# A change to a kernel

A Trainium2 kernel in raw Bass. Each change is traced through the code before it is run; then its result is given, and at the end why.

## The inputs

From the reference program:

~~~python
kernel_name = 'mk_macaron_d2_jaxref_r8_6435d7'
~~~

The reference program's inputs, by name, type and shape:

~~~text
L0_attn_x: float32 [8, 256, 128]
L0_attn_Wq: float32 [4, 128, 128]
L0_attn_bq: float32 [4, 128]
L0_attn_Wk: float32 [4, 128, 128]
L0_attn_bk: float32 [4, 128]
L0_attn_Wv: float32 [4, 128, 128]
L0_attn_bv: float32 [4, 128]
L0_attn_Wo: float32 [4, 128, 128]
L0_attn_bo: float32 [4, 128]
L0_attn_ln1_s: float32 [4, 128]
L0_attn_ln1_b: float32 [4, 128]
L0_attn_W1: float32 [4, 128, 512]
L0_attn_b1: float32 [4, 512]
L0_attn_W2: float32 [4, 512, 128]
L0_attn_b2: float32 [4, 128]
L0_attn_ln2_s: float32 [4, 128]
L0_attn_ln2_b: float32 [4, 128]
L0_ffn_router_w: float32 [8, 128]
L0_ffn_experts_bias: float32 [8]
L0_ffn_w1: float32 [8, 128, 256]
L0_ffn_w3: float32 [8, 128, 256]
L0_ffn_w2: float32 [8, 256, 128]
L0_ffn_sw1: float32 [1, 128, 256]
L0_ffn_sw3: float32 [1, 128, 256]
L0_ffn_sw2: float32 [1, 256, 128]
L1_attn_W_attn: float32 [128, 384]
L1_attn_b_attn: float32 [384]
L1_attn_W_proj: float32 [128, 128]
L1_attn_b_proj: float32 [128]
L1_ffn_gate_w: float32 [8, 128]
L1_ffn_w1: float32 [8, 128, 512]
L1_ffn_w2: float32 [8, 512, 128]
~~~

## The kernel

This version passes the check below. Parts that the changes do not touch are left out, as marked.

~~~python
from contextlib import ExitStack
import concourse.bass as bass
from concourse import mybir
F32 = mybir.dt.float32
F32R = mybir.dt.float32r
BF16 = mybir.dt.bfloat16
U32 = mybir.dt.uint32
ALU = mybir.AluOpType
ACT = mybir.ActivationFunctionType
AX = mybir.AxisListType
P = 128
SEQS, SEQ = 8, 256
TOK = SEQS * SEQ
TB = 512
NTB = TOK // TB
TILES = TOK // P
TPB = TB // P
SPB = TB // SEQ
EXP = 8
H0 = 256
HT0 = H0 // P
W0 = 2 * H0 + HT0 * P
UNITS0 = (EXP + 1) * HT0
F1 = 512
FT = F1 // P
CAP = 2 * SEQ // EXP
NBLK = 4
HEADS, HD = 16, 8
HG = 4
EPS_OUT, EPS_IN, EPS_Z = 1e-5, 1e-6, 1e-6
# ... lines 31 to 36 stand in the diff
NPB = COL_B1 + FT
COL_BA = NBLK * NPB
COL_BP = COL_BA + 3
COL_RW = COL_BP + 1
COL_GW = COL_RW + EXP
NPAR = COL_GW + EXP
# ... lines 43 to 53 left out
LN_FFN0, LN_FFN0B, LN_FFN1, LN_ATTN1, LN_FFN1B = range(5)
BANK_XC, BANK_VAR = 4, 2
LN, LN_EXP = "natural_log", "natural_log_exp_and_others"
# ... lines 57 to 67 left out
WB = 4 * P + 2 * F1
# ... lines 69 to 73 left out
class Steps:
    def __init__(self, eng, sem):
        self.eng, self.sem, self.base, self.n = eng, sem, 0, 0
    def did(self, ins):
        self.n += 1
        ins.then_inc(self.sem, 1)
        return self.base + self.n
    def wait(self, mark=None):
        self.eng.wait_ge(self.sem, self.base + self.n if mark is None else mark)
    def enter(self, i, per):
        self.start = self.base + self.n
        self.base, self.n, self.per = self.start + i * per, 0, per
    def leave(self, count):
        assert self.n == self.per, (self.n, self.per)
        self.base, self.n = self.start + count * self.per, 0
def mm3(pe, out, w_hi, w_lo, x_hi, x_lo, start=True, stop=True):
    pe.matmul(out, w_hi, x_hi, start=start, stop=False)
    pe.matmul(out, w_hi, x_lo, start=False, stop=False)
    return pe.matmul(out, w_lo, x_hi, start=False, stop=stop)
def f32(ap):
    return ap.bitcast(F32)
def macaron(nc, a, const, out):
    es = ExitStack()
    with es:
        def sem(name):
            return es.enter_context(nc.semaphore(name))
# ... lines 100 to 115 left out
        xr = sb("xr", [P, TOK])
# ... lines 117 to 119 left out
        par = sb("par", [P, NPAR])
        ident = sb("ident", [P, P])
        centre = sb("centre", [P, P])
        mean_w = sb("mean_w", [P, P])
        ident_b = sb("ident_b", [P, P], BF16)
        bias_e = sb("bias_e", [P, EXP])
        iota_e = sb("iota_e", [P, EXP])
# ... lines 127 to 135 left out
        w0_raw = Region(sb.at)("w0_raw", [P, EXP + 1, W0])
        hid = sb("hid", [P, FT, TB])
        wb = Region(sb.at)("wb", [P, NBLK, WB])
        hid_hi = sb("hid_hi", [P, FT, TB], F32R)
        hid_lo = sb("hid_lo", [P, FT, TB], F32R)
        we_raw = sb("we_raw", [P, 2, 2 * F1])
        h1 = Region(sb.at)
        h1_start = sb.at
        w0_hi = h1("w0_hi", [P, EXP + 1, W0], F32R)
        w0_lo = h1("w0_lo", [P, EXP + 1, W0], F32R)
        lg = h1("lg", [P, TILES, EXP])
        mx = h1("mx", [P, TILES, 8])
        ix = h1("ix", [P, TILES, 8], U32)
# ... lines 149 to 167 stand in the diff
        fh = ff("fh", [P, RING0, TB], F32R)
        fl = ff("fl", [P, RING0, TB], F32R)
        at = Region(h1.at)
        res = at("res", [P, TOK])
# ... lines 172 to 223 left out
        mneg = aa("mneg", [P, TPB, 2, HEADS])
# ... lines 225 to 227 left out
        yo = aa("yo", [P, TPB, P])
        yoT_hi = aa("yoT_hi", [P, TB], F32R)
        yoT_lo = aa("yoT_lo", [P, TB], F32R)
        cmask = aa("cmask", [P, 2, TB], BF16)
        ft_ = Region(max(fe.at, aa.at))
# ... lines 233 to 240 stand in the diff
            return t[:, tb * TB:(tb + 1) * TB] if isinstance(tb, int) else t[:, bass.ds(tb * TB, TB)]
        def at_(i):
# ... lines 243 to 245 left out
        w0_loaded = [sem(f"w0_loaded{e}") for e in range(3)]
        wb_loaded = sem("wb_loaded")
        a0_in = sem("a0_in")
        a0_matmul = [sem(f"a0_matmul{t}") for t in range(NTB)]
        a0_square = [sem(f"a0_square{t}") for t in range(NTB)]
        a0_scalar = [sem(f"a0_scalar{t}") for t in range(NTB)]
        a0_vector = [sem(f"a0_vector{t}") for t in range(NTB)]
# ... lines 253 to 259 stand in the diff
        y_done = sem("y_done")
# ... lines 261 to 275 stand in the diff
        we_hi_done = sem("we_hi_done")
        we_ready = [sem(f"we_ready{n}") for n in range(2)]
# ... lines 278 to 299 left out
        def _(sp):
            xf = a["L0_attn_x"].rearrange("s t d -> (s t) d")
# ... lines 302 to 307 stand in the diff
                         a["L0_attn_b1"].rearrange("i (t p) -> t i p", p=P)).then_inc(par_loaded, 16)
            sp.dma_start(prow[COL_BA:COL_BA + 3, :],
                         a["L1_attn_b_attn"].rearrange("(t p) -> t p", p=P)).then_inc(par_loaded, 16)
            sp.dma_start(prow[COL_BP:COL_BP + 1, :],
                         a["L1_attn_b_proj"].rearrange("(t p) -> t p", p=P)).then_inc(par_loaded, 16)
# ... lines 313 to 341 stand in the diff
                        sp.wait_ge(we_ready[1], call * EXP + e - 1)
                    sp.dma_start(we_raw[:, slot, 0:F1], a["L1_ffn_w1"][at_(e)].rearrange("a p n -> (a p) n")).then_inc(we_loaded[slot], 16)
                    sp.dma_start(we_raw[:, slot, F1:].rearrange("p (t n) -> p t n", t=FT),
                                 a["L1_ffn_w2"][at_(e)].rearrange("a (t p) n -> p (a t) n", p=P)).then_inc(we_loaded[slot], 16)
                if call == 0:
# ... lines 347 to 352 stand in the diff
            load_experts(0)
            sp.dma_start(wa_raw[:, 0:3 * P], a["L1_attn_W_attn"]).then_inc(wa_loaded, 16)
            sp.dma_start(wa_raw[:, 3 * P:], a["L1_attn_W_proj"]).then_inc(wa_loaded, 16)
            sp.dma_start(rope[:], const).then_inc(wa_loaded, 16)
            with sp.Fori(0, NTB) as tb:
                for s in range(SPB):
                    w = slice(s * SEQ, (s + 1) * SEQ)
                    sp.wait_ge(mT_done, tb * SPB + s + 1)
                    for h in range(2):
                        for g in range(4):
                            r, m = 32 * g + ROW_MAX + h, h * HEADS + g * HG
                            sp.dma_start(f32(stk[r:r + 1, 0, :, w]), f32(mT[m:m + HG, w])).then_inc(m_placed, 16)
            load_experts(1)
            of = out.rearrange("s t d -> (s t) d")
            for t in range(NTB):
                sp.wait_ge(out_copied, t + 1)
# ... lines 369 to 375 stand in the diff
                def xc(tb):
                    pe.wait_ge(ln_in, u0 + tb + 1)
                    for t, what, value in busy:
                        if t == tb:
                            pe.wait_ge(what, value)
                    pe.matmul(ps[:, BANK_XC + tb, :], centre[:], src(tb), start=True, stop=True).then_inc(xc_ready, 1)
                def var(tb):
                    pe.wait_ge(sq_ready, u0 + tb + 1)
                    if tb >= 2:
                        pe.wait_ge(log_done, u0 + tb - 1)
                    pe.matmul(ps[:, BANK_VAR + tb % 2, :], mean_w[:], ln_sq[:, tb, :],
                              start=True, stop=True).then_inc(var_ready, 1)
                def rest(made=0):
                    if made == 0:
                        xc(0)
                        made = 1
                    for tb in range(made, NTB):
                        xc(tb)
                        var(tb - made)
                    for tb in range(NTB - made, NTB):
                        var(tb)
                return xc, rest
# ... lines 398 to 449 stand in the diff
                pe.wait_ge(wb_loaded, 16 * (5 + NBLK))
                pe.wait_ge(a0_in, NTB)
                def centred(t, bank, n, b):
                    if b < 0:
                        pe.wait_ge(a0_in, t + 1)
                        src = blk(xr, t)
                    else:
                        pe.wait_ge(a0_vector[t], V0(f"res{n}", b))
                        src = blk(res, t)
                    pe.matmul(ps[:, bank, :], centre[:], src, start=True, stop=True).then_inc(a0_matmul[t], 1)
# ... lines 460 to 468 left out
                def up(t, bank, b, k):
                    pe.wait_ge(a0_vector[t], V0("z1", b))
                    pe.matmul(ps[:, bank, :], wb[:, b, (4 + k) * P:(5 + k) * P], blk(z, t),
                              start=True, stop=True).then_inc(a0_matmul[t], 1)
# ... lines 473 to 578 left out
                    def up(k):
                        s, ft = divmod(k, FT)
                        if ft == 0:
                            pe.wait_ge(we_ready[0], E0 + 2 * p + s + 1)
                        pe.wait_ge(gelu_done, F0 + 2 * FT * p + k + 1)
                        w = slice(ft * P, (ft + 1) * P)
                        x = slice(s * TB, (s + 1) * TB) if isinstance(p, int) else bass.ds(p * (2 * TB) + s * TB, TB)
                        mm3(pe, ps[:, k % FT, :], we_hi[:, s, w], we_lo[:, s, w], xg_hi[:, x], xg_lo[:, x]).then_inc(h_ready, 1)
# ... lines 587 to 629 left out
            def attn1():
# ... lines 631 to 652 left out
                def block_(tb, first):
# ... lines 654 to 686 left out
                    def outputs(s):
# ... lines 688 to 690 left out
                        for hg in range(HG):
                            for g in range(4):
                                h = 4 * hg + g
                                lo = hg % 2 * SEQ
# ... lines 695 to 742 left out
            pe.wait_ge(ident_ready, 1)
# ... lines 744 to 762 stand in the diff
            ffn1(1, LN_FFN1B)
            for t in range(NTB):
                pe.wait_ge(ln_in, NTB * (LN_FFN1B + 1) + t + 1)
                for q in range(TPB):
                    ins = pe.transpose(ps[:, t, q * P:(q + 1) * P], xr[:, t * TB + q * P:t * TB + (q + 1) * P], ident[:])
                ins.then_inc(outT_ready, 1)
        @block.scalar
        def _(act):
            own = Steps(act, act_step)
            def norm_parts(u0, which, scale=None, shift=None):
                def sq(tb):
                    act.wait_ge(xc_ready, u0 + tb + 1)
                    act.activation(ln_sq[:, tb, :], ps[:, BANK_XC + tb, :], ACT.Square).then_inc(sq_ready, 1)
                def log(tb):
                    act.wait_ge(var_ready, u0 + tb + 1)
                    act.activation(ln_rs[:, tb, :], ps[:, BANK_VAR + tb % 2, :], ACT.Ln, bias=eps[:, which:which + 1]).then_inc(log_done, 1)
                def exp(tb):
                    act.activation(ln_rs[:, tb, :], ln_rs[:, tb, :], ACT.Exp, scale=-0.5).then_inc(rs_ready, 1)
                def high(tb):
                    act.wait_ge(y_done, u0 + tb + 1)
                    if scale is None:
# ... lines 784 to 791 stand in the diff
                    for tb in range(made, NTB):
                        sq(tb)
                        log(tb - made)
                    for tb in range(NTB - made, NTB):
                        log(tb)
                    act.preload_act_table_set(LN_EXP)
                    act.wait_ge(log_done, u0 + NTB)
                    exp(0)
                    for tb in range(1, NTB):
                        exp(tb)
# ... lines 802 to 835 stand in the diff
                    return par[:, COL[name] * NBLK + b:COL[name] * NBLK + b + 1]
# ... lines 837 to 839 left out
                def root(t, n, b):
                    act.wait_ge(a0_matmul[t], M0(f"var{n}", b))
                    which = 0 if b < 0 else 1
                    act.activation(ln_rs[:, t, :], ps[:, A0_VAR, :], ACT.Ln, bias=eps[:, which:which + 1]).then_inc(a0_scalar[t], 1)
                    act.wait_ge(a0_scalar[t], S0(f"ln{n}", b))
                    act.activation(ln_rs[:, t, :], ln_rs[:, t, :], ACT.Exp, scale=-0.5).then_inc(a0_scalar[t], 1)
# ... lines 846 to 910 left out
                def split_high(e, slot, n):
                    if n == 0:
                        if call > 0 or not isinstance(e, int) or e > 0:
                            act.wait_ge(h_ready, F0 + FT * (e - 1))
                    else:
                        act.wait_ge(hw2_done, F0 + FT * e)
                    act.wait_ge(we_loaded[slot], (call * EXP + e + 2 - slot) * 16)
                    w = slice(n * F1, (n + 1) * F1)
                    act.copy(we_hi[:, slot, w], we_raw[:, slot, w]).then_inc(we_hi_done, 1)
# ... lines 920 to 1002 left out
                last_high(NTB - 1)
# ... lines 1004 to 1017 stand in the diff
            ffn0(1, LN_FFN0B)
            layer_norm(NTB * LN_FFN1, 0)
            ffn1(0, LN_FFN1)
            attn1()
            layer_norm(NTB * LN_FFN1B, 0)
            ffn1(1, LN_FFN1B)
            for t in range(NTB):
                act.wait_ge(outT_ready, t + 1)
                act.copy(z[:, t * TB:(t + 1) * TB], ps[:, t, :]).then_inc(out_copied, 1)
        @block.vector
        def _(dve):
            own = Steps(dve, dve_step)
            def halves(hi, lo, src):
                own.did(dve.tensor_copy(hi, src))
                own.wait()
                return dve.tensor_tensor(lo, src, f32(hi), ALU.subtract)
            def layer_norm(u0, scale=None, shift=None):
                def normal(tb):
                    dve.wait_ge(rs_ready, u0 + tb + 1)
                    y = blk(z, tb) if scale is None else ln_y[:, tb % 2, :]
                    dve.tensor_tensor(y, ps[:, BANK_XC + tb, :], ln_rs[:, tb, :], ALU.mult).then_inc(y_done, 1)
                    dve.wait_ge(y_done, u0 + tb + 1)
                    if scale is not None:
                        own.did(dve.tensor_scalar(blk(z, tb), y, scale, shift, ALU.mult, ALU.add))
                def low(tb):
                    dve.wait_ge(zh_done, u0 + tb + 1)
                    if scale is not None:
                        own.wait(last[tb])
                    dve.tensor_tensor(blk(z_lo, tb), blk(z, tb), f32(blk(z_hi, tb)), ALU.subtract).then_inc(z_ready, 1)
                last = []
                for tb in range(NTB):
                    normal(tb)
                    last.append(own.base + own.n)
                    if tb >= 1:
# ... lines 1052 to 1113 stand in the diff
                    return par[:, COL[name] * NBLK + b:COL[name] * NBLK + b + 1]
                def normal1(t, b):
                    dve.wait_ge(a0_scalar[t], S0("exp1", b))
                    dve.tensor_tensor(blk(z, t), ps[:, A0_XC1, :], ln_rs[:, t, :], ALU.mult).then_inc(a0_vector[t], 1)
                    dve.wait_ge(a0_vector[t], V0("y1", b))
                    dve.tensor_scalar(blk(z, t), blk(z, t), column("ln1_s", b), column("ln1_b", b),
                                      ALU.mult, ALU.add).then_inc(a0_vector[t], 1)
                def refine(t, b):
                    which = 0 if b < 0 else 1
# ... lines 1123 to 1310 left out
                def places(n):
                    if n >= 2:
                        dve.wait_ge(scat_ready, n0 + n - 1)
                    for q in range(TPB):
                        ins = dve.tensor_scalar(oht[:, n % 2, q, :], iota_t[:], icol[:, n, q:q + 1], None, ALU.is_equal)
                        if q < TPB - 1:
                            own.did(ins)
                    ins.then_inc(oht_done, 1)
                def add(tb):
                    dve.wait_ge(scat_ready, n0 + SPB * (tb + 1))
                    dve.tensor_tensor(blk(xr, tb), ps[:, 6 + tb % 2, :], blk(xr, tb), ALU.add).then_inc(ln_in, 1)
# ... lines 1322 to 1330 left out
            def attn1():
# ... lines 1332 to 1351 left out
                def block_(tb, first):
# ... lines 1353 to 1397 left out
                    dve.sem_inc(half_free["b"], 1)
# ... lines 1399 to 1403 left out
                    block_(i + 1, False)
                own.leave(NTB - 1)
# ... lines 1406 to 1432 stand in the diff
            layer_norm(NTB * LN_FFN0B)
            ffn0(1, LN_FFN0B)
            layer_norm(NTB * LN_FFN1)
            ffn1(0, LN_FFN1)
            attn1()
            layer_norm(NTB * LN_FFN1B)
            ffn1(1, LN_FFN1B)
        @block.gpsimd
        def _(pool):
            own = Steps(pool, pool_step)
            own.did(pool.memset(ident[:], 0.0))
            own.wait()
            pool.affine_select(out=ident[:], in_=ident[:], pattern=[[-1, P]], compare_op=ALU.not_equal,
                               fill=1.0, base=0, channel_multiplier=1).then_inc(ident_ready, 1)
            own.did(pool.memset(mean_w[:], 1.0 / P))
            own.did(pool.memset(ones_row[:], 1.0))
            for n, v in enumerate((EPS_OUT, EPS_IN, EPS_Z)):
# ... lines 1450 to 1461 stand in the diff
            own.did(pool.affine_select(out=m88[:], in_=m88[:], pattern=[[-EXP, SEQS], [-1, EXP]],
                                       compare_op=ALU.not_equal, fill=1.0, base=0, channel_multiplier=1))
            own.did(pool.affine_select(out=nsel[:], in_=nsel[:], pattern=[[-EXP, SEQS], [0, P]],
                                       compare_op=ALU.is_ge, fill=0.0, base=0, channel_multiplier=1))
            own.wait()
            own.did(pool.affine_select(out=nsel[:], in_=nsel[:], pattern=[[EXP, SEQS], [0, P]],
                                       compare_op=ALU.is_ge, fill=0.0, base=EXP - 1, channel_multiplier=-1))
            own.did(pool.iota(iota_e[:], pattern=[[1, EXP]], base=0, channel_multiplier=0, allow_small_or_imprecise_dtypes=True))
            own.did(pool.iota(iota_p[:], pattern=[[P, 2]], base=0, channel_multiplier=1, allow_small_or_imprecise_dtypes=True))
# ... lines 1471 to 1479 stand in the diff
                    pool.wait_ge(fhi_done, U + n + 1)
# ... lines 1481 to 1486 stand in the diff
                        w = slice(n * F1, (n + 1) * F1)
                        pool.wait_ge(we_hi_done, (call * EXP + e) * 2 + n + 1)
                        pool.tensor_tensor(we_lo[:, slot, w], we_raw[:, slot, w], f32(we_hi[:, slot, w]), ALU.subtract).then_inc(we_ready[n], 1)
# ... lines 1490 to 1492 left out
                for n in range(SEQS):
                    pool.wait_ge(yh_done, call * SEQS + n + 1)
                    pool.tensor_tensor(y_lo[:, n % 4, :, :], ysc[:, n % 4, :, :], f32(y_hi[:, n % 4, :, :]), ALU.subtract).then_inc(ys_done, 1)
            def attn1_masks():
# ... lines 1497 to 1500 left out
                for n, (sign, width, base) in enumerate(((-1, P, 0), (-1, SEQ, P))):
                    own.did(pool.affine_select(out=cmask[:, n, :], in_=cmask[:, n, :], pattern=[[0, TB // width], [sign, width]],
                                               compare_op=ALU.is_ge, fill=NEG, base=base, channel_multiplier=-sign))
# ... lines 1504 to 1510 left out
            def attn1():
                with pool.Fori(0, NTB) as tb:
                    for s in range(SPB):
                        for n, k in enumerate((0, 2, 1)):
# ... lines 1515 to 1517 left out
                            pool.affine_select(out=e, in_=e, pattern=[[0, 4], [0, 4 if k == 2 else 2], [1, P]],
                                               compare_op=ALU.is_ge, fill=0.0, base=0, channel_multiplier=-1).then_inc(causal_done, 1)
# ... lines 1520 to 1574 left out
~~~

## The check

Each version is built for the chip and then run in the instruction-level simulator with its race detector on. The run must end, and the outputs must be finite and agree with the reference within bounds. A version can fail by a data race, a semaphore race, a deadlock, NaN or inf, wrong values, a read of memory that it has not written, or a refusal by the build. The simulator fills memory that was never written with NaN and refuses most reads of bytes that still belong to an earlier tile.

## Change 1, to the kernel above

~~~diff
--- before.py
+++ after.py
@@ -31,6 +31,9 @@
 NEG = -1e30
 LAG0, RING0 = 4, 6
 ALL0 = NTB * UNITS0
+SHARED0 = NTB * HT0
+CW_RING = 4
+ROUTED0 = NTB * EXP
 PAR_NAMES = ["bq", "bk", "bv", "bo", "ln1_s", "ln1_b", "b2", "ln2_s", "ln2_b"]
 COL = {n: k for k, n in enumerate(PAR_NAMES)}
 COL_B1 = len(PAR_NAMES)
@@ -149,19 +152,16 @@
         ixf = h1("ixf", [P, TILES, 2])
         pr = h1("pr", [P, 2, TILES])
         e21 = h1("e21", [P, TILES])
-        den = h1("den", [P, TILES])
         oh1 = h1("oh1", [P, TILES, EXP])
         oh2 = h1("oh2", [P, TILES, EXP])
-        cw2 = h1("cw2", [P, TILES, 2, EXP])
-        cw_r = h1("cw_r", [P, TILES, EXP], F32R)
-        cwT = h1("cwT", [2 * EXP, TOK], F32R)
-        sel16 = h1("sel16", [2 * EXP, EXP, P], F32R)
+        cwc = h1("cwc", [P, EXP, TILES])
+        cwT = h1("cwT", [P, P])
+        cwb = h1("cwb", [P, CW_RING, TB])
         fd = Region(h1.at)
         x_tok = fd("x_tok", [P, TILES, P])
         prow = fd("prow", [NPAR, P])
         ones_row = fd("ones_row", [1, P])
         be_row = fd("be_row", [1, EXP])
-        sel16_f = fd("sel16_f", [2 * EXP, EXP, P])
         ff = Region(h1.at)
         fs = ff("fs", [P, 2, TB])
         fp = ff("fp", [P, RING0, TB])
@@ -233,8 +233,19 @@
         wa_raw = ft_("wa_raw", [P, 4 * P])
         rope = ft_("rope", [P, HG * P + 3])
         ps = es.enter_context(nc.psum_tensor("ps", [P, 8, TB], F32))
-        OUT0, CW0 = (4, 5), (6, 7)
+        OUT0 = (4, 5, 6, 7)
+        LG_BANK, CW_BANK = OUT0[0], OUT0[3]
+        cw_dram = nc.dram_tensor("cw_spread", [EXP, TOK], F32, kind="Internal").ap()
+        def unit0(n):
+            if n < SHARED0:
+                return n // HT0, 0, n % HT0
+            tb, k = divmod(n - SHARED0, EXP * HT0)
+            return tb, 1 + k // HT0, k % HT0
+        def last0(tb):
+            return SHARED0 + (tb + 1) * EXP * HT0 - 1
+        LAST0 = [last0(tb) for tb in range(NTB)]
         LAG1 = 3
+        XT_BANKS = (0, 1, 6, 7)
         A0_WO, A0_XC2, A0_VAR, A0_K, A0_Q, A0_V, A0_XC1 = range(7)
         A0_UP = (A0_XC1, 7, A0_K, A0_Q)
         def blk(t, tb):
@@ -253,7 +264,7 @@
         ident_ready, const_ready = sem("ident_ready"), sem("const_ready")
         pool_step, act_step, dve_step = sem("pool_step"), sem("act_step"), sem("dve_step")
         xT_ready = sem("xT_ready")
-        par_ready = sem("par_ready")
+        par_ready, centre_ready = sem("par_ready"), sem("centre_ready")
         ln_in = sem("ln_in")
         xc_ready, sq_ready = sem("xc_ready"), sem("sq_ready")
         var_ready, rs_ready = sem("var_ready"), sem("rs_ready")
@@ -261,15 +272,15 @@
         log_done = sem("log_done")
         zh_done = sem("zh_done")
         z_ready = sem("z_ready")
-        w0_hi_ready, w0_ready = sem("w0_hi_ready"), sem("w0_ready")
+        w0_hi_ready, w0_split, w0_low = sem("w0_hi_ready"), sem("w0_split"), sem("w0_low")
         lg_ready, e21_ready, e21_in = sem("lg_ready"), sem("e21_ready"), sem("e21_in")
         cw_ready, cwT_ps, cwT_ready = sem("cw_ready"), sem("cwT_ps"), sem("cwT_ready")
+        cw_stored, cw_spread = sem("cw_stored"), [sem(f"cw_spread{n}") for n in range(CW_RING)]
         gu_ready, silu_done = sem("gu_ready"), sem("silu_done")
         prod_done = sem("prod_done")
         fhi_done, flo_done = sem("fhi_done"), sem("flo_done")
         w2_done = sem("w2_done")
         weighed = sem("weighed")
-        cwp_ready = sem("cwp_ready")
         h_ready = sem("h_ready")
         gelu_done, hl_done, hw2_done = sem("gelu_done"), sem("hl_done"), sem("hw2_done")
         we_loaded = [sem(f"we_loaded{n}") for n in range(2)]
@@ -302,6 +313,10 @@
             for t in range(NTB):
                 sp.dma_start(x_tok[:, t * TPB:(t + 1) * TPB, :],
                              xf[t * TB:(t + 1) * TB, :].rearrange("(q p) d -> p q d", p=P)).then_inc(x_loaded[t], 16)
+            sp.dma_start(w0_raw[:, 0, 0:H0], a["L0_ffn_sw1"][0]).then_inc(w0_loaded[0], 16)
+            sp.dma_start(w0_raw[:, 0, H0:2 * H0], a["L0_ffn_sw3"][0]).then_inc(w0_loaded[0], 16)
+            sp.dma_start(w0_raw[:, 0, 2 * H0:W0].rearrange("p (t d) -> p t d", t=HT0),
+                         a["L0_ffn_sw2"][0].rearrange("(t p) d -> p t d", p=P)).then_inc(w0_loaded[0], 16)
             for k, name in enumerate(PAR_NAMES):
                 sp.dma_start(prow[k * NBLK:(k + 1) * NBLK, :], a["L0_attn_" + name]).then_inc(par_loaded, 16)
             sp.dma_start(prow[COL_B1 * NBLK:NPB * NBLK, :],
@@ -313,29 +328,41 @@
             sp.dma_start(prow[COL_RW:COL_RW + EXP, :], a["L0_ffn_router_w"]).then_inc(par_loaded, 16)
             sp.dma_start(prow[COL_GW:COL_GW + EXP, :], a["L1_ffn_gate_w"]).then_inc(par_loaded, 16)
             sp.dma_start(be_row[:], a["L0_ffn_experts_bias"].rearrange("(a e) -> a e", a=1)).then_inc(par_loaded, 16)
-            for g in range(3):
-                if g == 0:
-                    sp.dma_start(w0_raw[:, 0, 0:H0], a["L0_ffn_sw1"][0]).then_inc(w0_loaded[g], 16)
-                    sp.dma_start(w0_raw[:, 0, H0:2 * H0], a["L0_ffn_sw3"][0]).then_inc(w0_loaded[g], 16)
-                    sp.dma_start(w0_raw[:, 0, 2 * H0:W0].rearrange("p (t d) -> p t d", t=HT0),
-                                 a["L0_ffn_sw2"][0].rearrange("(t p) d -> p t d", p=P)).then_inc(w0_loaded[g], 16)
+            for g, lo, hi in ((1, 0, 4), (2, 4, 8)):
+                sp.dma_start(w0_raw[:, 1 + lo:1 + hi, 0:H0],
+                             a["L0_ffn_w1"][lo:hi].rearrange("e p h -> p e h")).then_inc(w0_loaded[g], 16)
+                sp.dma_start(w0_raw[:, 1 + lo:1 + hi, H0:2 * H0],
+                             a["L0_ffn_w3"][lo:hi].rearrange("e p h -> p e h")).then_inc(w0_loaded[g], 16)
+                for t in range(HT0):
+                    sp.dma_start(w0_raw[:, 1 + lo:1 + hi, 2 * H0 + t * P:2 * H0 + (t + 1) * P],
+                                 a["L0_ffn_w2"][lo:hi, t * P:(t + 1) * P, :].rearrange("e p d -> p e d"),
+                                 ).then_inc(w0_loaded[g], 16)
+            def load_blocks(k):
+                if k == 0:
+                    sp.wait_ge(w0_split, 5)
+                    sp.wait_ge(w0_low, 4)
+                if k < 4:
+                    sp.dma_start(wb[:, :, k * P:(k + 1) * P],
+                                 a["L0_attn_" + ("Wq", "Wk", "Wv", "Wo")[k]].rearrange("i p n -> p i n")).then_inc(wb_loaded, 16)
+                elif k == 4:
+                    sp.dma_start(wb[:, :, 4 * P:4 * P + F1], a["L0_attn_W1"].rearrange("i p n -> p i n")).then_inc(wb_loaded, 16)
                 else:
-                    lo, hi = (0, 4) if g == 1 else (4, 8)
-                    sp.dma_start(w0_raw[:, 1 + lo:1 + hi, 0:H0],
-                                 a["L0_ffn_w1"][lo:hi].rearrange("e p h -> p e h")).then_inc(w0_loaded[g], 16)
-                    sp.dma_start(w0_raw[:, 1 + lo:1 + hi, H0:2 * H0],
-                                 a["L0_ffn_w3"][lo:hi].rearrange("e p h -> p e h")).then_inc(w0_loaded[g], 16)
-                    for t in range(HT0):
-                        sp.dma_start(w0_raw[:, 1 + lo:1 + hi, 2 * H0 + t * P:2 * H0 + (t + 1) * P],
-                                     a["L0_ffn_w2"][lo:hi, t * P:(t + 1) * P, :].rearrange("e p d -> p e d"),
-                                     ).then_inc(w0_loaded[g], 16)
-            sp.wait_ge(w0_ready, 3)
-            for n, w in enumerate(("Wq", "Wk", "Wv", "Wo")):
-                sp.dma_start(wb[:, :, n * P:(n + 1) * P], a["L0_attn_" + w].rearrange("i p n -> p i n")).then_inc(wb_loaded, 16)
-            sp.dma_start(wb[:, :, 4 * P:4 * P + F1], a["L0_attn_W1"].rearrange("i p n -> p i n")).then_inc(wb_loaded, 16)
-            for i in range(NBLK):
-                sp.dma_start(wb[:, i, 4 * P + F1:].rearrange("p (t n) -> p t n", t=FT),
-                             a["L0_attn_W2"][i].rearrange("(t p) n -> p t n", p=P)).then_inc(wb_loaded, 16)
+                    i = k - 5
+                    sp.dma_start(wb[:, i, 4 * P + F1:].rearrange("p (t n) -> p t n", t=FT),
+                                 a["L0_attn_W2"][i].rearrange("(t p) n -> p t n", p=P)).then_inc(wb_loaded, 16)
+            def spread_weights(call):
+                sp.wait_ge(cwT_ready, call + 1)
+                sp.dma_start(cw_dram.rearrange("e (t p) -> (e t) p", p=P), cwT[:]).then_inc(cw_stored, 16)
+                sp.wait_ge(cw_stored, 16 * (call + 1))
+                for x in range(ROUTED0):
+                    tb, e = divmod(x, EXP)
+                    if x >= CW_RING:
+                        sp.wait_ge(weighed, (call * ROUTED0 + x - CW_RING + 1) * HT0)
+                    sp.dma_start(cwb[:, x % CW_RING, :], cw_dram[e:e + 1, tb * TB:(tb + 1) * TB].broadcast_to([P, TB]),
+                                 ).then_inc(cw_spread[x % CW_RING], 16)
+                    if call == 0 and EXP <= x < EXP + 5 + NBLK:
+                        load_blocks(x - EXP)
+            spread_weights(0)
             def load_experts(call):
                 def load(e, slot, first):
                     if not first:
@@ -347,6 +374,8 @@
                     sp.wait_ge(z_ready, NTB * LN_FFN0B + NTB)
                 for e in range(2):
                     load(e, e, call == 0)
+                if call == 0:
+                    spread_weights(1)
                 with sp.Fori(1, EXP // 2) as pair:
                     for slot in range(2):
                         load(pair * 2 + slot, slot, False)
@@ -369,7 +398,7 @@
                 sp.dma_start(of[t * TB:(t + 1) * TB, :].rearrange("(q p) d -> p q d", p=P),
                              z[:, t * TB:(t + 1) * TB].rearrange("p (q d) -> p q d", q=TPB)).then_inc(out_stored, 16)
             sp.wait_ge(out_stored, 16 * NTB)
-        W0_LOTS = [(0, 1, 3), (1, 5, 4), (5, 9, 4)]
+        W0_LOADS, W0_EARLY, W0_LATE = (3, 4, 4), (4, 5, 6, 7), (6, 8, 10, 12)
         @block.tensor
         def _(pe):
             def norm_parts(u0, src, busy=()):
@@ -398,52 +427,48 @@
             def layer_norm(u0, src, busy=()):
                 norm_parts(u0, src, busy)[1]()
             def ffn0(call, ln):
-                u0 = NTB * ln
-                for t in range(TILES):
-                    pe.wait_ge(z_ready, u0 + t // TPB + 1)
-                    ins = pe.matmul(ps[:, 3, t * EXP:(t + 1) * EXP], z[:, t * P:(t + 1) * P],
-                                    par[:, COL_RW:COL_RW + EXP], start=True, stop=True)
-                ins.then_inc(lg_ready, 1)
-                pe.wait_ge(cw_ready, call + 1)
-                for t in range(TILES):
-                    ins = pe.transpose(ps[0:2 * EXP, t // TPB, t % TPB * P:(t % TPB + 1) * P],
-                                       cw2[:, t, :, :].rearrange("p a e -> p (a e)"), ident[:])
-                    if t % TPB == TPB - 1:
-                        ins.then_inc(cwT_ps, 1)
-                pe.wait_ge(cwT_ready, NTB * (call + 1))
-                pe.wait_ge(w0_ready, len(W0_LOTS))
-                U, X, W = call * ALL0, call * NTB * EXP, call * NTB * EXP * HT0
-                out_done, o0 = (a0_in, 0) if call == 0 else (ln_in, NTB * (ln + 1))
+                u0, U = NTB * ln, call * ALL0
+                def logits(tb):
+                    pe.wait_ge(z_ready, u0 + tb + 1)
+                    for t in range(tb * TPB, (tb + 1) * TPB):
+                        ins = pe.matmul(ps[:, LG_BANK, t * EXP:(t + 1) * EXP], z[:, t * P:(t + 1) * P],
+                                        par[:, COL_RW:COL_RW + EXP], start=True, stop=True)
+                    if tb == NTB - 1:
+                        ins.then_inc(lg_ready, 1)
+                def weights():
+                    pe.wait_ge(cw_ready, call + 1)
+                    pe.transpose(ps[:, CW_BANK, 0:P], cwc[:].rearrange("p e t -> p (e t)"), ident[:]).then_inc(cwT_ps, 1)
                 def up(n):
-                    tb, k = divmod(n, UNITS0)
-                    e, j = divmod(k, HT0)
+                    tb, e, j = unit0(n)
                     if n >= 2:
                         pe.wait_ge(prod_done, U + n - 1)
+                    if call == 0 and j == 0 and (e > 0 or n == 0) and tb == 0:
+                        if e <= 4:
+                            pe.wait_ge(w0_split, e + 1)
+                        else:
+                            pe.wait_ge(w0_low, e - 4)
                     for b, c in ((0, 0), (2, H0)):
                         w = slice(c + j * P, c + (j + 1) * P)
                         ins = mm3(pe, ps[:, b + n % 2, :], w0_hi[:, e, w], w0_lo[:, e, w], blk(z_hi, tb), blk(z_lo, tb))
                     ins.then_inc(gu_ready, 1)
-                def weights(tb, e):
-                    x = tb * EXP + e - 1
-                    if x >= 2:
-                        pe.wait_ge(weighed, W + HT0 * (x - 1))
-                    pe.matmul(ps[:, CW0[x % 2], :], sel16[:, e - 1, :], blk(cwT, tb), start=True, stop=True).then_inc(cwp_ready, 1)
                 def down(n):
-                    tb, k = divmod(n, UNITS0)
-                    e, j = divmod(k, HT0)
+                    tb, e, j = unit0(n)
                     pe.wait_ge(flo_done, U + n + 1)
-                    if k == 0 and tb >= 2:
-                        pe.wait_ge(out_done, o0 + tb - 1)
+                    if n == SHARED0 - HT0:
+                        pe.wait_ge(cwT_ready, call + 1)
                     w = slice(2 * H0 + j * P, 2 * H0 + (j + 1) * P)
-                    mm3(pe, ps[:, OUT0[tb % 2], :], w0_hi[:, e, w], w0_lo[:, e, w], fh[:, n % RING0, :], fl[:, n % RING0, :],
-                        start=(k == 0), stop=(k == UNITS0 - 1)).then_inc(w2_done, 1)
-                for n in range(ALL0):
-                    tb, k = divmod(n, UNITS0)
-                    if k >= HT0 and k % HT0 == 0:
-                        weights(tb, k // HT0)
+                    mm3(pe, ps[:, OUT0[tb], :], w0_hi[:, e, w], w0_lo[:, e, w], fh[:, n % RING0, :], fl[:, n % RING0, :],
+                        start=(e == 0 and j == 0), stop=(e == EXP and j == HT0 - 1)).then_inc(w2_done, 1)
+                logits(0)
+                up(0)
+                for tb in range(1, NTB):
+                    logits(tb)
+                for n in range(1, ALL0):
                     up(n)
                     if n >= LAG0:
                         down(n - LAG0)
+                    if n == LAG0 + 1:
+                        weights()
                 for n in range(ALL0 - LAG0, ALL0):
                     down(n)
             def attn0():
@@ -744,19 +769,20 @@
             for t in range(NTB):
                 pe.wait_ge(x_loaded[t], 16)
                 for q in range(TPB):
-                    ins = pe.transpose(ps[:, t, q * P:(q + 1) * P], x_tok[:, t * TPB + q, :], ident[:])
+                    ins = pe.transpose(ps[:, XT_BANKS[t], q * P:(q + 1) * P], x_tok[:, t * TPB + q, :], ident[:])
                 ins.then_inc(xT_ready, 1)
+            pe.wait_ge(const_ready, 1)
+            pe.wait_ge(centre_ready, 1)
+            layer_norm(NTB * LN_FFN0, lambda tb: blk(xr, tb))
             pe.wait_ge(par_loaded, 16 * (len(PAR_NAMES) + 6))
-            pe.wait_ge(const_ready, 1)
-            pe.transpose(ps[:, 7, 0:NPAR], prow[:], ident[0:NPAR, 0:NPAR])
-            pe.matmul(ps[:, 7, P:P + EXP], ones_row[:], be_row[:], start=True, stop=True).then_inc(par_ready, 1)
+            pe.transpose(ps[:, XT_BANKS[0], 0:NPAR], prow[:], ident[0:NPAR, 0:NPAR])
+            pe.matmul(ps[:, XT_BANKS[0], P:P + EXP], ones_row[:], be_row[:], start=True, stop=True).then_inc(par_ready, 1)
             pe.wait_ge(par_ready, 2)
-            layer_norm(NTB * LN_FFN0, lambda tb: blk(xr, tb))
             ffn0(0, LN_FFN0)
             attn0()
             layer_norm(NTB * LN_FFN0B, lambda tb: blk(xr, tb))
             ffn0(1, LN_FFN0B)
-            layer_norm(NTB * LN_FFN1, lambda tb: blk(xr, tb), [(0, ln_in, NTB * (LN_FFN1 + 1))])
+            layer_norm(NTB * LN_FFN1, lambda tb: blk(xr, tb))
             ffn1(0, LN_FFN1)
             attn1()
             layer_norm(NTB * LN_FFN1B, lambda tb: blk(xr, tb), [(0, half_free["b"], 1 + NTB * PER_HALF["b"])])
@@ -784,8 +810,9 @@
                         act.copy(blk(z_hi, tb), blk(z, tb)).then_inc(zh_done, 1)
                     else:
                         act.activation(blk(z_hi, tb), ln_y[:, tb % 2, :], ACT.Identity, scale=scale, bias=shift).then_inc(zh_done, 1)
-                def rest(made=0):
-                    act.preload_act_table_set(LN)
+                def rest(made=0, loaded=False):
+                    if not loaded:
+                        act.preload_act_table_set(LN)
                     if made == 0:
                         sq(0)
                         made = 1
@@ -802,34 +829,43 @@
                         high(tb - 1)
                     high(NTB - 1)
                 return sq, rest
-            def layer_norm(u0, which):
-                norm_parts(u0, which)[1]()
+            def layer_norm(u0, which, loaded=False):
+                norm_parts(u0, which)[1](0, loaded)
             def ffn0(call, ln):
-                act.wait_ge(e21_in, call + 1)
-                act.activation(e21[:], e21[:], ACT.Exp).then_inc(e21_ready, 1)
-                for t in range(NTB):
-                    act.wait_ge(cwT_ps, call * NTB + t + 1)
-                    act.copy(cwT[:, t * TB:(t + 1) * TB], ps[0:2 * EXP, t, :]).then_inc(cwT_ready, 1)
+                U, W = call * ALL0, call * (ALL0 - SHARED0)
                 act.preload_act_table_set("silu_and_others")
-                U = call * ALL0
                 def gate(n):
                     act.wait_ge(gu_ready, U + n + 1)
                     if n >= 2:
                         act.wait_ge(prod_done, U + n - 1)
                     act.activation(fs[:, n % 2, :], ps[:, n % 2, :], ACT.Silu).then_inc(silu_done, 1)
                 def high(n):
-                    tb, k = divmod(n, UNITS0)
-                    if k < HT0:
+                    if n < SHARED0:
                         act.wait_ge(prod_done, U + n + 1)
                     else:
-                        act.wait_ge(weighed, (call * NTB + tb) * EXP * HT0 + k - HT0 + 1)
+                        act.wait_ge(weighed, W + n - SHARED0 + 1)
                     if n >= RING0:
                         act.wait_ge(w2_done, U + n - RING0 + 1)
                     act.copy(fh[:, n % RING0, :], fp[:, n % RING0, :]).then_inc(fhi_done, 1)
+                def weigh_two():
+                    act.wait_ge(e21_in, call + 1)
+                    act.activation(e21[:], e21[:], ACT.Tanh, scale=0.5).then_inc(e21_ready, 1)
+                def weights():
+                    act.wait_ge(cwT_ps, call + 1)
+                    act.copy(cwT[:], ps[:, CW_BANK, 0:P]).then_inc(cwT_ready, 1)
+                def split_high(e):
+                    act.wait_ge(w0_loaded[2], 16 * W0_LOADS[2])
+                    act.copy(w0_hi[:, e, :], w0_raw[:, e, :]).then_inc(w0_hi_ready, 1)
                 for n in range(ALL0):
                     gate(n)
+                    if n == 1:
+                        weigh_two()
                     if n >= 1:
                         high(n - 1)
+                    if n == LAG0 + 1:
+                        weights()
+                    if call == 0 and n in W0_LATE:
+                        split_high(5 + W0_LATE.index(n))
                 high(ALL0 - 1)
             def attn0():
                 def column(name, b):
@@ -1004,14 +1040,12 @@
             for h in "ab":
                 act.sem_inc(half_free[h], 1)
             act.sem_inc(gelu_done, FT)
+            act.preload_act_table_set(LN)
             for t in range(NTB):
                 act.wait_ge(xT_ready, t + 1)
-                act.copy(xr[:, t * TB:(t + 1) * TB], ps[:, t, :]).then_inc(ln_in, 1)
+                act.copy(xr[:, t * TB:(t + 1) * TB], ps[:, XT_BANKS[t], :]).then_inc(ln_in, 1)
             act.wait_ge(const_ready, 1)
-            layer_norm(NTB * LN_FFN0, 0)
-            lo, hi, loads = W0_LOTS[2]
-            act.wait_ge(w0_loaded[2], 16 * loads)
-            act.copy(w0_hi[:, lo:hi, :], w0_raw[:, lo:hi, :]).then_inc(w0_hi_ready, 1)
+            layer_norm(NTB * LN_FFN0, 0, True)
             ffn0(0, LN_FFN0)
             attn0()
             layer_norm(NTB * LN_FFN0B, 0)
@@ -1052,62 +1086,71 @@
                         low(tb - 1)
                 low(NTB - 1)
             def ffn0(call, ln):
-                dve.wait_ge(lg_ready, call + 1)
-                own.did(dve.tensor_tensor(lg[:], ps[:, 3, 0:TILES * EXP].rearrange("p (t e) -> p t e", e=EXP),
-                                          bias_e[:, None, :].broadcast_to([P, TILES, EXP]), ALU.add))
-                own.wait()
-                for t in range(TILES):
-                    m = own.did(dve.max(mx[:, t, :], lg[:, t, :]))
-                own.wait()
-                for t in range(TILES):
-                    own.did(dve.max_index(ix[:, t, :], mx[:, t, :], lg[:, t, :]))
-                dve.tensor_tensor(e21[:], mx[:, :, 1], mx[:, :, 0], ALU.subtract).then_inc(e21_in, 1)
-                own.wait()
-                own.did(dve.tensor_copy(ixf[:], ix[:, :, 0:2]))
-                dve.wait_ge(e21_ready, call + 1)
-                own.did(dve.tensor_scalar(den[:], e21[:], 1.0, None, ALU.add))
-                own.wait()
-                own.did(dve.reciprocal(pr[:, 0, :], den[:]))
-                own.wait()
-                own.did(dve.tensor_tensor(pr[:, 1, :], e21[:], pr[:, 0, :], ALU.mult))
+                U, W = call * ALL0, call * (ALL0 - SHARED0)
+                out_done = a0_in if call == 0 else ln_in
                 full = [P, TILES, EXP]
-                for n, oh in ((0, oh1), (1, oh2)):
-                    own.did(dve.tensor_tensor(oh[:], iota_e[:, None, :].broadcast_to(full),
-                                              ixf[:, :, n:n + 1].broadcast_to(full), ALU.is_equal))
-                own.wait()
-                for n, oh in ((0, oh1), (1, oh2)):
-                    own.did(dve.tensor_tensor(oh[:], oh[:], pr[:, n, :, None].broadcast_to(full), ALU.mult))
-                own.wait()
-                own.did(dve.tensor_tensor(oh1[:], oh1[:], oh2[:], ALU.add))
-                own.wait()
-                own.did(dve.tensor_copy(cw_r[:], oh1[:]))
-                own.wait()
-                own.did(dve.tensor_copy(cw2[:, :, 0, :], f32(cw_r[:])))
-                own.did(dve.tensor_tensor(cw2[:, :, 1, :], oh1[:], f32(cw_r[:]), ALU.subtract))
-                own.wait()
-                dve.sem_inc(cw_ready, 1)
-                U = call * ALL0
-                out_done, o0 = (a0_in, 0) if call == 0 else (ln_in, NTB * (ln + 1))
+                def best():
+                    dve.wait_ge(lg_ready, call + 1)
+                    own.did(dve.tensor_tensor(lg[:], ps[:, LG_BANK, 0:TILES * EXP].rearrange("p (t e) -> p t e", e=EXP),
+                                              bias_e[:, None, :].broadcast_to(full), ALU.add))
+                    own.wait()
+                    for t in range(TILES):
+                        own.did(dve.max(mx[:, t, :], lg[:, t, :]))
+                    own.wait()
+                    dve.tensor_tensor(e21[:], mx[:, :, 0], mx[:, :, 1], ALU.subtract).then_inc(e21_in, 1)
+                def places(lo, hi):
+                    for t in range(lo, hi):
+                        own.did(dve.max_index(ix[:, t, :], mx[:, t, :], lg[:, t, :]))
+                def choose():
+                    own.wait()
+                    own.did(dve.tensor_copy(ixf[:], ix[:, :, 0:2]))
+                    dve.wait_ge(e21_ready, call + 1)
+                    own.did(dve.tensor_scalar(pr[:, 0, :], e21[:], 0.5, 0.5, ALU.mult, ALU.add))
+                    own.did(dve.tensor_scalar(pr[:, 1, :], e21[:], -0.5, 0.5, ALU.mult, ALU.add))
+                    own.wait()
+                    for n, oh in ((0, oh1), (1, oh2)):
+                        own.did(dve.tensor_tensor(oh[:], iota_e[:, None, :].broadcast_to(full),
+                                                  ixf[:, :, n:n + 1].broadcast_to(full), ALU.is_equal))
+                    own.wait()
+                    for n, oh in ((0, oh1), (1, oh2)):
+                        own.did(dve.tensor_tensor(oh[:], oh[:], pr[:, n, :, None].broadcast_to(full), ALU.mult))
+                    own.wait()
+                    dve.tensor_tensor(cwc[:].rearrange("p e t -> p t e"), oh1[:], oh2[:], ALU.add).then_inc(cw_ready, 1)
                 def product(n):
-                    tb, k = divmod(n, UNITS0)
                     f = fp[:, n % RING0, :]
                     dve.wait_ge(silu_done, U + n + 1)
                     if n >= RING0:
                         dve.wait_ge(flo_done, U + n - RING0 + 1)
                     dve.tensor_tensor(f, fs[:, n % 2, :], ps[:, 2 + n % 2, :], ALU.mult).then_inc(prod_done, 1)
-                    if k >= HT0:
-                        x = tb * EXP + k // HT0 - 1
-                        dve.wait_ge(cwp_ready, call * NTB * EXP + x + 1)
-                        dve.wait_ge(prod_done, U + n + 1)
-                        dve.tensor_tensor(f, f, ps[:, CW0[x % 2], :], ALU.mult).then_inc(weighed, 1)
+                def weigh(n):
+                    f = fp[:, n % RING0, :]
+                    x = call * ROUTED0 + (n - SHARED0) // HT0
+                    dve.wait_ge(cw_spread[x % CW_RING], 16 * (x // CW_RING + 1))
+                    dve.wait_ge(prod_done, U + n + 1)
+                    dve.tensor_tensor(f, f, cwb[:, x % CW_RING, :], ALU.mult).then_inc(weighed, 1)
                 def add(tb):
-                    dve.wait_ge(w2_done, U + (tb + 1) * UNITS0)
-                    dve.scalar_tensor_tensor(out=blk(xr, tb), in0=ps[:, OUT0[tb % 2], :], scalar=0.5, in1=blk(xr, tb),
+                    dve.wait_ge(w2_done, U + last0(tb) + 1)
+                    dve.scalar_tensor_tensor(out=blk(xr, tb), in0=ps[:, OUT0[tb], :], scalar=0.5, in1=blk(xr, tb),
                                              op0=ALU.mult, op1=ALU.add).then_inc(out_done, 1)
-                for n in range(ALL0):
+                def split(e):
+                    dve.wait_ge(w0_loaded[1], 16 * W0_LOADS[1])
+                    halves(w0_hi[:, e, :], w0_lo[:, e, :], w0_raw[:, e, :]).then_inc(w0_split, 1)
+                product(0)
+                best()
+                product(1)
+                places(0, TILES // 2)
+                product(2)
+                places(TILES // 2, TILES)
+                product(3)
+                choose()
+                for n in range(4, ALL0):
                     product(n)
-                    if n >= UNITS0 and n % UNITS0 == LAG0 + 1:
-                        add(n // UNITS0 - 1)
+                    if n >= SHARED0:
+                        weigh(n)
+                    if call == 0 and n in W0_EARLY:
+                        split(1 + W0_EARLY.index(n))
+                    if n - LAG0 - 2 in LAST0:
+                        add(LAST0.index(n - LAG0 - 2))
                 add(NTB - 1)
             def attn0():
                 def column(name, b):
@@ -1406,27 +1449,22 @@
                 normalise_last(NTB - 1)
                 last_low(NTB - 1)
                 add_last(NTB - 1)
-            def split_w0(n):
-                lo, hi, loads = W0_LOTS[n]
-                dve.wait_ge(w0_loaded[n], 16 * loads)
-                halves(w0_hi[:, lo:hi, :], w0_lo[:, lo:hi, :], w0_raw[:, lo:hi, :]).then_inc(w0_ready, 1)
             dve.sem_inc(oh_done, 2)
             dve.sem_inc(xg_done, 2)
             dve.sem_inc(ye_done, 2)
             dve.sem_inc(hl_done, FT)
             dve.wait_ge(ident_ready, 1)
-            own.did(dve.tensor_scalar(centre[:], ident[:], -1.0 / P, None, ALU.add))
+            dve.tensor_scalar(centre[:], ident[:], -1.0 / P, None, ALU.add).then_inc(centre_ready, 1)
             own.did(dve.tensor_copy(ident_b[:], ident[:]))
+            dve.wait_ge(w0_loaded[0], 16 * W0_LOADS[0])
+            halves(w0_hi[:, 0, :], w0_lo[:, 0, :], w0_raw[:, 0, :]).then_inc(w0_split, 1)
             dve.wait_ge(const_ready, 2)
-            own.did(dve.tensor_copy(sel16[:], sel16_f[:]))
             own.did(dve.tensor_reduce(m8[:], m88[:].rearrange("r n e -> r e n"), AX.X, ALU.add))
             own.wait()
             dve.wait_ge(par_ready, 1)
-            dve.tensor_copy(par[:], ps[:, 7, 0:NPAR])
-            dve.tensor_copy(bias_e[:], ps[:, 7, P:P + EXP]).then_inc(par_ready, 1)
-            dve.wait_ge(par_ready, 2)
-            split_w0(0)
-            split_w0(1)
+            own.did(dve.tensor_copy(par[:], ps[:, XT_BANKS[0], 0:NPAR]))
+            dve.tensor_copy(bias_e[:], ps[:, XT_BANKS[0], P:P + EXP]).then_inc(par_ready, 1)
+            own.wait()
             layer_norm(NTB * LN_FFN0)
             ffn0(0, LN_FFN0)
             attn0()
@@ -1450,12 +1488,6 @@
                 own.did(pool.memset(eps[:, n:n + 1], v))
             own.wait()
             pool.sem_inc(const_ready, 1)
-            own.did(pool.memset(sel16_f[:], 0.0))
-            own.wait()
-            for half in range(2):
-                own.did(pool.affine_select(out=sel16_f[:], in_=sel16_f[:], pattern=[[-1, EXP], [0, P]],
-                                           compare_op=ALU.not_equal, fill=1.0, base=-EXP * half, channel_multiplier=1))
-                own.wait()
             own.did(pool.memset(m88[:], 0.0))
             own.did(pool.memset(nsel[:], 1.0))
             own.wait()
@@ -1471,9 +1503,6 @@
             own.did(pool.iota(iota_t[:], pattern=[[1, SEQ]], base=0, channel_multiplier=0, allow_small_or_imprecise_dtypes=True))
             own.wait()
             pool.sem_inc(const_ready, 1)
-            lo, hi, _ = W0_LOTS[2]
-            pool.wait_ge(w0_hi_ready, 1)
-            pool.tensor_tensor(w0_lo[:, lo:hi, :], w0_raw[:, lo:hi, :], f32(w0_hi[:, lo:hi, :]), ALU.subtract).then_inc(w0_ready, 1)
             def ffn0(call):
                 U = call * ALL0
                 for n in range(ALL0):
@@ -1481,6 +1510,10 @@
                     if n >= RING0:
                         pool.wait_ge(w2_done, U + n - RING0 + 1)
                     pool.tensor_tensor(fl[:, n % RING0, :], fp[:, n % RING0, :], f32(fh[:, n % RING0, :]), ALU.subtract).then_inc(flo_done, 1)
+                    if call == 0 and n in W0_LATE:
+                        e = 5 + W0_LATE.index(n)
+                        pool.wait_ge(w0_hi_ready, W0_LATE.index(n) + 1)
+                        pool.tensor_tensor(w0_lo[:, e, :], w0_raw[:, e, :], f32(w0_hi[:, e, :]), ALU.subtract).then_inc(w0_low, 1)
             def ffn1(call):
                 def split_low(e, slot):
                     for n in range(2):
~~~

### Trace

1. The hunks, in order.
- Constants: SHARED0=8, CW_RING=4, ROUTED0=32; ALL0 stays 4·18=72.
- h1 region: den, cw2, cw_r, sel16 go, and sel16_f goes from fd; cwc, a [P,P] cwT and the cwb ring come.
- Banks: OUT0=4..7, LG_BANK=4, CW_BANK=7, XT_BANKS=(0,1,6,7); a DRAM scratch cw_dram; helpers unit0 and last0.
- Semaphores: centre_ready, w0_split, w0_low, cw_stored, cw_spread[4] added; w0_ready, cwp_ready removed.
- SP: the shared expert loads early, `load_blocks` is interleaved in `spread_weights`, and spread_weights(1) sits inside load_experts(0).
- PE, ACT, DVE and Pool ffn0: shared units first, then routed ones; logits and weight transposes overlap; w0 splits are spread over units.
- Startup: par transposes move behind the first layer norm; the busy wait of LN_FFN1 is dropped.

2. Space and aliases. Removed from h1: 64+1024+512+8192+4096 = 13888 bytes. Added: 512+512+8192 = 9216. The region shrinks. fd (x_tok, prow) and ff (fs, fp) begin at the same byte. x_tok covers fs and fp slots 0 and 1; prow lies in slot 2. The writers of fs wait gu_ready, which comes from PE matmuls after the x_tok and prow reads; the Trainium skill's TensorE page has matmuls complete in program order. fp follows silu_done, so the alias is safe.

3. Startup banks. xc(2) writes bank 6, which held x block 2: `pe.wait_ge(ln_in, u0 + tb + 1)` is 3, ACT's third copy. xc(3) and bank 7 wait for 4. The par transposes reuse bank 0 behind ln_in≥1. Can PE's layer norm need DVE, which is itself waiting for par_ready 1? xc needs ln_in and centre_ready, var needs sq_ready and log_done, all from ACT or from DVE's first line. PE gets through and then supplies par_ready.

4. bias_e is written with par_ready's second increment, and DVE no longer waits par_ready 2; its `own.wait()` covers only par. Does `best()` read bias_e unordered? It waits lg_ready, which PE gives after `pe.wait_ge(par_ready, 2)`. Conversely PE waits par_ready 2 but reads par: logits wait z_ready, issued by DVE after own.wait on the par copy. Both edges exist. ones_row, mean_w and eps stand before const_ready 1; iota_e before 2, which DVE awaits.

5. Start of ffn0. logits(0) writes bank 4 after z_ready u0+1, so sq(0) and normal(0) have read it. up(0) writes banks 0 and 2; the log reads of bank 2 are complete, since ACT waits log_done u0+NTB before exp(0). logits(1..3) stay in bank 4 on disjoint columns, each complete in one matmul, so clearing bits does no damage.

6. Bank 4 is also OUT0[0]. Can down(0) overwrite logits that best() is still reading? product(0) precedes best(), so flo_done 1 alone proves nothing. But down(0) is issued after up(4), which waits prod_done 3, that is product(2). On DVE, best() and its own.wait come before product(1). Ordered. Bank 7: transposes at n=5 after z_ready 4; ACT copies; down(6) starts tb 3's group at n==SHARED0-HT0=6 and waits cwT_ready. Ordered too.

7. Progress of the prologue. ACT: gate(0), gate(1), weigh_two (needs best, which needs lg_ready and product(0)), high(0). up(2) needs prod_done 1 only. DVE: product(3), then choose, which needs e21_ready from ACT's n=1. PE: up(5) needs prod_done 4, then down(1) needs flo_done 2, then cw_ready from choose. ACT n=5: high(4) needs product(4), then cwT_ps. No edge returns.

8. Weight splits. DVE splits experts 1..4 at n=4..7; w0_split reaches 5 with the startup one. up(8), e=1, waits 2; up(14), e=4, waits 5. Experts 5..8 go high on ACT at n=6,8,10,12 and low on Pool at the same units. up(16) waits w0_low 1. Pool at n=6 first needs fhi_done 7, made by ACT at n=7, after its split at n=6. Load counts are 3, 4, 4 DMAs, matching W0_LOADS. `halves` waits on the high copy before the subtract.

9. wb aliases w0_raw: w0_raw is 9·768·4=27648 bytes, hid takes 8192, then wb begins, inside expert 2. load_blocks(0) waits w0_split 5 and w0_low 4, so every raw read, ACT's included through w0_hi_ready, is over. It is called at x=8, after weights 0..8 were sent. w0_low 4 needs Pool's n=12, hence weigh(12), x=2. No cycle. x=8..16 makes nine calls, matching `16 * (5 + NBLK)`.

10. The spread path. cwc flattened is e·16+t; after transposing, cwT's partition e·16+t holds 128 tokens, and "(e t) p" stores row e as 2048 tokens. The read is tb·512 of row e: right. SP waits cw_stored in full before reading the DRAM bytes, as the DMA page requires. The source repeats, the destination does not.

11. The ring. Load x waits weighed (call·32+x−3)·2, both units of x−4. x=4 waits 2; x=31 in call 1 waits (32+28)·2=120. DVE waits `16 * (x // CW_RING + 1)` with the call included: call 1, x=32 gives 144 on slot 0, its ninth load. One DMA per slot semaphore is in flight. For call 1's first four, could slots or cw_dram still be read by call 0? cwT_ready 2 descends from all weigh steps of call 0 through attn0. cwT itself was read before cw_stored.

12. spread_weights(1) blocks SP before the later expert loads; ffn0(1) needs none of these, and they feed ffn1 afterwards. No loop. load_experts' own waits are unaltered there.

13. Main loop. weigh(8) is x=0, weigh(71) is x=31. ACT's `weighed, W + n - SHARED0 + 1` with W=64 per call matches the 64 weighs. fp slot n%6 waits flo_done n−5; fh waits w2_done n−5, and down(n−6) is issued two units earlier. last0 = 23, 39, 55, 71; adds run at DVE n=29, 45, 61 and the end. Four accumulation groups are interleaved but in four banks, each with start on its e=0, j=0 only.

14. LN_FFN1 without busy: xc(tb) writes bank 4+tb after ln_in 8+tb+1, the very add(tb) that read that bank. var(0) in bank 2 follows flo_done 72, hence all products. For attn0, `pe.wait_ge(a0_in, NTB)` covers all adds.

15. Numbers. 0.5+0.5·tanh(d/2) is sigmoid(m0−m1), the old 1/(1+exp(m1−m0)); the second weight is its complement. Tanh under "silu_and_others" is not listed by the Trainium skill, but ScalarE's page says a load is put before any activation that needs one. The transposes are fp32 with an fp32 identity, like x_tok's. Pool touches SBUF only.

16. Weighing. No fault followed. The riskiest access is down(0) on the logits' bank, closed by `pe.wait_ge(prod_done, U + n - 1)` in up(4). Remaining doubt lies with left-out lines and builder calls such as the internal DRAM tensor. The forecast is a pass.

Verdict before the run: it passes the check (chance of passing: 82 in 100).

### Result

The version passed the check. It also gave the right result on a Trainium2 chip.

## Why change 1 passed

A near version deadlocked:

~~~text
DeadlockException: Deadlock detected!
simulate(): machine quiescent with 23 timeline(s) still parked — deadlock:
  Core 0: PL waits for ACT, ACT waits for DVE, DVE waits for SP, SP waits for PL.
  The program has branches, so an instruction said to be still to come may never run.
  Core 0: PL is stuck at I-9453 (EventSemaphore, just before kernel.py:1505): fhi_done (Sem160) is 8 and must be >= 9. ACT I-4496 (TensorCopy, kernel.py:842) would add
~~~

From that version to this one:

~~~diff
--- before.py
+++ after.py
@@ -338,4 +338,17 @@
                                  a["L0_ffn_w2"][lo:hi, t * P:(t + 1) * P, :].rearrange("e p d -> p e d"),
                                  ).then_inc(w0_loaded[g], 16)
+            def load_blocks(k):
+                if k == 0:
+                    sp.wait_ge(w0_split, 5)
+                    sp.wait_ge(w0_low, 4)
+                if k < 4:
+                    sp.dma_start(wb[:, :, k * P:(k + 1) * P],
+                                 a["L0_attn_" + ("Wq", "Wk", "Wv", "Wo")[k]].rearrange("i p n -> p i n")).then_inc(wb_loaded, 16)
+                elif k == 4:
+                    sp.dma_start(wb[:, :, 4 * P:4 * P + F1], a["L0_attn_W1"].rearrange("i p n -> p i n")).then_inc(wb_loaded, 16)
+                else:
+                    i = k - 5
+                    sp.dma_start(wb[:, i, 4 * P + F1:].rearrange("p (t n) -> p t n", t=FT),
+                                 a["L0_attn_W2"][i].rearrange("(t p) n -> p t n", p=P)).then_inc(wb_loaded, 16)
             def spread_weights(call):
                 sp.wait_ge(cwT_ready, call + 1)
@@ -348,12 +361,6 @@
                     sp.dma_start(cwb[:, x % CW_RING, :], cw_dram[e:e + 1, tb * TB:(tb + 1) * TB].broadcast_to([P, TB]),
                                  ).then_inc(cw_spread[x % CW_RING], 16)
-            sp.wait_ge(w0_split, 5)
-            sp.wait_ge(w0_low, 4)
-            for n, w in enumerate(("Wq", "Wk", "Wv", "Wo")):
-                sp.dma_start(wb[:, :, n * P:(n + 1) * P], a["L0_attn_" + w].rearrange("i p n -> p i n")).then_inc(wb_loaded, 16)
-            sp.dma_start(wb[:, :, 4 * P:4 * P + F1], a["L0_attn_W1"].rearrange("i p n -> p i n")).then_inc(wb_loaded, 16)
-            for i in range(NBLK):
-                sp.dma_start(wb[:, i, 4 * P + F1:].rearrange("p (t n) -> p t n", t=FT),
-                             a["L0_attn_W2"][i].rearrange("(t p) n -> p t n", p=P)).then_inc(wb_loaded, 16)
+                    if call == 0 and EXP <= x < EXP + 5 + NBLK:
+                        load_blocks(x - EXP)
             spread_weights(0)
             def load_experts(call):
~~~

The easiest place to break is SP's in-order queue. `load_blocks(0)` waits `sp.wait_ge(w0_low, 4)`, and Pool gives the fourth only at n=12. There `fhi_done` must be 13, so ACT needs `weighed` 5, and DVE must weigh n=12 (x=2) from a weight block that SP sends.

The line that keeps it right is `if call == 0 and EXP <= x < EXP + 5 + NBLK:`. Block 0 is loaded only after the DMA for x=8 is issued, and that DMA already waited for `weighed` (8-4+1)·2 = 10.

The near version put both w0 waits before `spread_weights(0)`, so no block was sent. Its message shows Pool with `fhi_done` 8, needing 9, which is n=8, the first routed unit. By the code `w0_low` then stands at 1, from n=6, while SP needs 4. The printed ring PL, ACT, DVE, SP, PL fits: ACT likely waits for `weighed` 1, DVE likely for `cw_spread[0]`; the message does not print those two waits.

The rule comes from code and message: a wait on a queue must not precede the issue of work that its own increments depend on. The version passed the simulator and gave the right result on the chip.

The trace in hindsight. The forecast was right. Step 9 decided it: "w0_low 4 needs Pool's n=12, hence weigh(12), x=2" recounts correctly (12-8+1 = 5, and (12-8)//2 = 2), as do the nine calls x=8 to 16. The near version's deadlock is the cycle that step closed, though step 16 named the logits' bank as the riskiest access. One number in step 14 is false: before LN_FFN1 the last down is in call 1, where U is 72, so `pe.wait_ge(flo_done, U + n + 1)` is 144 and not 72; its conclusion, that all products come first, holds. Step 9's overlay of `w0_raw`, `hid` and `wb` rests on the left-out `Region`; step 14's `ln_in` counts rest partly on left-out attn0 lines. The passing run, with the right result on the chip, settles step 15's doubt over Tanh after `silu_and_others` and step 16's over the internal DRAM tensor.

To carry over. When loads and their waits move within one engine's queue, take each wait's last increment and trace back which DMAs it needs; those must be issued before the wait on that queue, counted to the exact loop trip.
